# One transformer layer: attention, layer norms and a gated feed-forward network

A Trainium2 kernel in raw Bass for eight cores, and a series of changes to it. Each change is traced through the code, then its result is given.

The builder traces instructions into five streams, one for each engine, and `emit` gives every instruction explicit semaphore waits and one increment. Sixteen blocks of 512 rows are projected to K and V, and four of them to Q, while attention for the first query tile and the row statistics of x are interleaved with them. For the other three query tiles, K, V and Q return from DRAM through `kring`, `vring` and `qring`. `merge` interleaves those attention steps with the output projection, the layer norms and the feed-forward items according to item weights, and calls `tick` once per item to run delayed steps. Buffers share one SBUF slab at fixed offsets, three PSUM banks go round through `fq`, and free-lists of tokens such as `rfree`, `io_free` and `kr_free` order each reuse.

## The inputs

The reference program's inputs, by name, type and shape, before any split over the cores:

~~~text
L0_attn_x: float32 [2, 8192, 1024]
L0_attn_Wq: float32 [1024, 1024]
L0_attn_Wk: float32 [1024, 1024]
L0_attn_Wv: float32 [1024, 1024]
L0_attn_Wo: float32 [1024, 1024]
L0_ffn_w1_w: float32 [4096, 1024]
L0_ffn_w1_s: float32 [4096]
L0_ffn_w2_w: float32 [4096, 1024]
L0_ffn_w2_s: float32 [4096]
L0_ffn_h1_w: float32 [4096, 4096]
L0_ffn_h1_s: float32 [4096]
L0_ffn_h2_w: float32 [4096, 4096]
L0_ffn_h2_s: float32 [4096]
L0_ffn_w3_w: float32 [1024, 4096]
L0_ffn_w3_s: float32 [1024]
~~~

## The kernel

This version passes the check below. Parts that the changes do not touch are left out, as marked.

~~~python
import numpy as np
from contextlib import ExitStack
import concourse.bass as bass
import concourse.mybir as mybir
from concourse.bass_utils import run_bass_kernel_spmd
F32 = mybir.dt.float32
BF16 = mybir.dt.bfloat16
AF = mybir.ActivationFunctionType
ALU = mybir.AluOpType
D, NH, DH, NCD, DHID, NCH = 1024, 16, 64, 8, 4096, 32
S_ALL, T_OWN = 8192, 2048
QT = 512
NQT = T_OWN // QT
BLK = 512
NBLK = S_ALL // BLK
NKC = S_ALL // 128
CK = 1024
NCK = S_ALL // CK
EPS_LN = 1e-5
EPS_ATT = 1e-6
ATT_SCALE = DH ** -0.5
INV_SQRT2 = 0.7071067811865476
WO0, W12_0, H1_0, H2_0, W3_0, NWB = 0, 2, 18, 50, 82, 90
ENGS = ("pe", "act", "dve", "sy", "gp")
class Item:
    def __init__(self, cost, fn, blk=None, last=False):
        self.w, self.fn, self.blk, self.last = cost, fn, blk, last
class Builder:
    def __init__(self):
        self.nc = bass.Bass("TRN2", target_bir_lowering=False)
        self.ctx = ExitStack()
        self.streams = {e: [] for e in ENGS}
        self.sems, self.cnt = {}, {}
        self.waited = {e: {} for e in ENGS}
    def sem(self, name):
        self.sems[name] = self.ctx.enter_context(self.nc.semaphore(name))
        self.cnt[name] = 0
        return name
    def emit(self, eng, fn, waits=(), inc=None, n=1):
# ... lines 40 to 49 left out
        def closure(e, fn=fn, wl=wl, h=h, n=n):
            for hw, v in wl:
                e.wait_ge(hw, v)
            fn(e).then_inc(h, n)
        self.streams[eng].append(closure)
        return (inc, self.cnt[inc])
    def dma(self, eng, dst, src, sem, waits=()):
        return self.emit(eng, lambda e: e.dma_start(dst, src), waits, inc=sem, n=16)
    def act(self, out, in_, func, waits, **more):
        return self.emit("act", lambda e: e.activation(out, in_, func, **more), waits)
    def now(self, *engs):
        return [(s, self.cnt[s]) for s in engs if self.cnt[s] > 0]
    def put_off(self, ticks, fn):
        self.steps.append((self.ticks + ticks, fn))
    def tick(self):
        self.ticks += 1
        due = [fn for t, fn in self.steps if t <= self.ticks]
        self.steps = [(t, fn) for t, fn in self.steps if t > self.ticks]
        for fn in due:
            fn()
    def place(self, name, cols, dtype, off_kb, parts=128):
        off = int(off_kb * 1024)
        t = self.nc.alloc_sbuf_tensor_at(name, [parts, cols], dtype, offset=self.base + off)
        return t
    def tensors(self):
        nc = self.nc
        def din(n, s):
            return nc.dram_tensor(n, s, F32, kind="ExternalInput").ap()
        self.xT = din("xT", [NBLK, 128, NCD * BLK])
        self.xr = din("xr", [NKC, 128, D])
        self.wqkv = {n: din(n, [128, NCD * D]) for n in ("wq", "wk", "wv")}
        self.wb = din("wb", [NWB, 128, 4096])
        self.s1, self.s2 = din("s1", [128, NCH]), din("s2", [128, NCH])
        self.hs1, self.hs2 = din("hs1", [128, NCH]), din("hs2", [128, NCH])
        self.s3 = din("s3", [128, NCD])
        self.ident = din("ident", [128, 128])
        self.out = nc.dram_tensor("out", [NQT, NCD, 128, QT], F32, kind="ExternalOutput").ap()
        self.K_sc = nc.dram_tensor("K_sc", [NCD, 128, S_ALL], BF16).ap()
        self.V_sc = nc.dram_tensor("V_sc", [NCD, 128, S_ALL], BF16).ap()
        self.Q_sc = nc.dram_tensor("Q_sc", [NQT, NCD, 128, QT], BF16).ap()
        self.y1_sc = nc.dram_tensor("y1_sc", [NQT, NCD, 128, QT], F32).ap()
        self.slab = self.ctx.enter_context(nc.sbuf_tensor("slab", [128, 207 * 1024], mybir.dt.uint8))
        self.base = nc.sbuf_base - 207 * 1024
        P = self.place
# ... lines 94 to 107 left out
        def sm(name, cols, dtype=F32):
            nonlocal small
            t = P(name, cols, dtype, small)
            small += -(-cols * (4 if dtype == F32 else 2) // 32) * 32 / 1024
            return t
# ... lines 113 to 115 left out
        self.rk, self.rv = sm("rk", NKC), sm("rv", NKC)
        self.s1b, self.s2b = sm("s1b", NCH), sm("s2b", NCH)
        self.hs1b, self.hs2b = sm("hs1b", NCH), sm("hs2b", NCH)
        self.he1, self.he2 = sm("he1", NCH), sm("he2", NCH)
        self.hh1, self.hh2 = sm("hh1", NCH), sm("hh2", NCH)
        self.s3b = sm("s3b", 8)
        self.epsl = sm("epsl", 8)
# ... lines 123 to 141 left out
        self.stgA = P("stgA", NCD * D, F32, b + 120)
        self.io = [P(f"io{i}", QT, F32, b + 2 * i) for i in range(4)]
        self.y1b = P("y1b", NCD * QT, BF16, b + 8)
        self.ln2 = P("ln2", NCD * QT, BF16, b + 8)
        self.wring = [P(f"wring{i}", 4096, BF16, b + 16 + 8 * i) for i in range(3)]
        self.tmp = [P(f"tmp{i}", QT, F32, b + 40 + 2 * i) for i in range(4)]
        self.asq = P("asq", NCD * 2 * QT, BF16, b + 48)
        self.y1 = P("y1", NCD * QT, F32, b + 48)
        self.kring = [P(f"kring{i}", CK, BF16, b + 64 + 2 * i) for i in range(4)]
        self.fb1 = P("fb1", NCH * QT, BF16, b + 72)
        self.fb2 = P("fb2", NCH * QT, BF16, b + 104)
        self.f = P("f", NCD * QT, BF16, b + 104)
        self.fsq = P("fsq", NCD * QT, BF16, b + 112)
        self.tmp += [P(f"tmp{i}", QT, F32, b + 136 + 2 * (i - 4)) for i in (4, 5)]
        self.y1sq = [P(f"y1sq{i}", QT, BF16, b + (140 + i if i < 4 else 156 + i)) for i in range(NCD)]
        self.vring = [P(f"vring{i}", CK, BF16, b + 144 + 2 * i) for i in range(4)]
        self.lnm = [P(f"lnm{i}", QT, F32, b + 152 + 2 * i) for i in range(2)]
        self.lnr = [P(f"lnr{i}", QT, F32, b + 156 + 2 * i) for i in range(2)]
        self.rsx = P("rsx", QT, F32, b + 154)
        self.xs = [P(f"xs{i}", QT, F32, b + (64 if i < 4 else 136) + 2 * i) for i in range(NCD)]
        self.qst8 = [P(f"qst8_{i}", QT, BF16, 12 + i) for i in range(8)]
        ps = lambda n, c: self.ctx.enter_context(nc.psum_tensor(n, [128, c], F32))
        self.psS = ps("psS", 2048)
        self.psO = ps("psO", 512)
        self.psF = [ps(f"psF{i}", 512) for i in range(3)]
    def semaphores(self):
        names = ["pe", "act", "dve", "gp", "ld_c", "ld_wf0", "ld_wf1", "ld_wf2", "ld_wf3", "ld_wv0", "ld_wv1", "ld_wv2",
                 "ld_wv3", "ld_wq0", "ld_wq1", "ld_wq2", "ld_wq3",
                 "ld_x0", "ld_x1", "ld_r0", "ld_r1", "ld_w0", "ld_w1", "ld_w2",
                 "ld_k0", "ld_k1", "ld_k2", "ld_k3", "ld_v0", "ld_v1", "ld_v2", "ld_v3", "ld_q0", "ld_q1",
                 "ld_i0", "ld_i1", "ld_i2", "ld_i3", "st_k0", "st_k1", "st_v0", "st_v1", "st_q0", "st_q1", "st_q2", "st_q3", "st_q4", "st_q5", "st_q6", "st_q7", "st_y",
                 "st_o0", "st_o1", "st_o2", "st_o3"]
        for s in names:
            self.sem(s)
    def bank(self):
        i = self.fq.pop(0)
        return i, self.f_free[i]
    def give(self, i, waits):
        self.f_free[i] = list(waits)
        self.fq.append(i)
    def tslot(self):
        i = self.tn % 6
        self.tn += 1
        return i, self.t_free[i]
    def start(self):
        E = self.emit
        self.fq, self.f_free = [0, 1, 2], [[], [], []]
        E("gp", lambda e: e.memset(self.onesb[:], 1.0))
        E("gp", lambda e: e.memset(self.onesf[:], 1.0))
        self.ones_ok = [E("gp", lambda e: e.memset(self.epsl[:], EPS_LN))]
        self.xfree = [[], []]
        self.load_x(0)
        toks = {}
        quarter = [slice(i * 2 * D, (i + 1) * 2 * D) for i in range(4)]
        toks["wk"] = [self.dma("sy", self.stgA[:, sl], self.wqkv["wk"][:, sl], f"ld_wf{i}")
                      for i, sl in enumerate(quarter)]
        self.rfree = [[], []]
        self.xr_tok = {}
        toks["wv"] = [self.dma("sy", self.stgB[:, sl], self.wqkv["wv"][:, sl], f"ld_wv{i}")
                      for i, sl in enumerate(quarter)]
        for t in range(2):
            self.load_r(t)
        for src, dst in ((self.s1, self.s1b), (self.s2, self.s2b), (self.hs1, self.hs1b),
                         (self.hs2, self.hs2b), (self.ident, self.idt)):
            self.dma("sy", dst[:], src, "ld_c")
        self.c_ok = [self.dma("sy", self.s3b[:], self.s3, "ld_c")]
        self.w_ok["wk"] = self.fold(self.stgA, self.wbf["wk"], toks["wk"], 0)
        toks["wq"] = [self.dma("sy", self.stgA[:, sl], self.wqkv["wq"][:, sl], f"ld_wq{i}", self.w_ok["wk"])
                      for i, sl in enumerate(quarter)]
        self.load_x(1, toks["wv"][-1:])
        items = self.proj_items(0)
        for it in items[:4]:
            it.fn()
        self.w_ok["wv"] = self.fold(self.stgB, self.wbf["wv"], toks["wv"], 1)
        for i, it in enumerate(items[4:8]):
            self.stats_tile(i)
            it.fn()
        self.stats_rows(0, 4)
        self.vfree = [list(self.w_ok["wv"]), list(self.w_ok["wv"])]
        for i, it in enumerate(items[8:16]):
            it.fn()
            if i % 2:
                self.stats_tile(4 + i // 2)
            if i == 3:
                self.w_ok["wq"] = self.fold(self.stgA, self.wbf["wq"], toks["wq"], 0)
        for i, it in enumerate(items[16:]):
            it.fn()
            if i % 2 and i < 8:
                self.stats_tile(8 + i // 2)
        self.stats_rows(4, 12)
        for src, e_, h_ in ((self.hs1b, self.he1, self.hh1), (self.hs2b, self.he2, self.hh2)):
            E("dve", lambda e, s=src, d=e_: e.tensor_scalar_mul(d[:], s[:], INV_SQRT2), self.c_ok)
            E("dve", lambda e, s=src, d=h_: e.tensor_scalar_mul(d[:], s[:], 0.5), self.c_ok)
# ... lines 235 to 252 left out
    def load_x(self, b, waits=()):
        p = b % 2
        src = self.xT[b if b < NBLK else b - NBLK + 2]
        self.xtok[b] = self.dma("gp", self.xTb[p][:], src, f"ld_x{p}", self.xfree[p] + list(waits))
    def load_r(self, t):
        p = t % 2
        self.xr_tok[t] = self.dma("sy", self.xrb[p][:], self.xr[t], f"ld_r{p}", self.rfree[p])
    def stats_tile(self, t):
        p = t % 2
        E = self.emit
# ... lines 263 to 277 left out
    def proj_items(self, pos):
        E = self.emit
# ... lines 280 to 283 left out
        def k_item(oc):
            bk, fw = self.bank()
            def mm(e):
                for ic in range(NCD):
                    i = e.matmul(self.psF[bk][:], self.wbf["wk"][:, ic * D + oc * 128: ic * D + oc * 128 + 128],
                                 x[:, ic * BLK:(ic + 1) * BLK], start=(ic == 0), stop=(ic == NCD - 1))
                return i
# ... lines 291 to 294 left out
            if oc == NCD - 1:
                self.k_ok[b] = [d]
                dst = bass.AP(self.K_sc.tensor, b * BLK, [[S_ALL, 128], [128 * S_ALL, NCD], [1, BLK]])
                src = bass.AP(self.kblk[p], 0, [[NCD * BLK, 128], [BLK, NCD], [1, BLK]])
                self.k_st[b] = self.dma("sy", dst, src, f"st_k{p}", [d])
        def v_item(tk, oh):
            bk, fw = self.bank()
            tg = b * 4 + tk
            def mm(e):
                for ic in range(NCD):
                    i = e.matmul(self.psF[bk][:], x[:, ic * BLK + tk * 128: ic * BLK + tk * 128 + 128],
                                 self.wbf["wv"][:, ic * D + oh * 512: ic * D + oh * 512 + 512],
                                 start=(ic == 0), stop=(ic == NCD - 1))
                return i
# ... lines 309 to 337 left out
            def mm(e):
                for ic in range(NCD):
                    i = e.matmul(self.psF[bk][:], self.wbf["wq"][:, ic * D + oc * 128: ic * D + oc * 128 + 128],
                                 x[:, ic * BLK:(ic + 1) * BLK], start=(ic == 0), stop=(ic == NCD - 1))
                return i
# ... lines 343 to 369 left out
    def x_done(self, b):
        self.xfree[b % 2] = self.now("pe")
        if b + 2 < NBLK + 2:
            self.load_x(b + 2)
    def att_batch(self, kt, koff, k_w, vt, voff, v_w, q_ap, q_w, kcg, first, last, add, done, evac=None,
                  rs=None):
        E = self.emit
# ... lines 377 to 381 left out
            def mm(e, j=j):
                for h in range(2):
                    i = e.matmul(self.psS[:, j * 1024 + h * 512: j * 1024 + h * 512 + 512],
                                 kt[h * 64:h * 64 + 64, koff + j * 128: koff + j * 128 + 128],
                                 q_ap[h * 64:h * 64 + 64], start=True, stop=True)
                return i
# ... lines 388 to 425 left out
    def att_close(self):
        prev, self.pend = self.pend, None
        if prev is not None:
            prev()
    def adds(self, dst, fresh):
        def add(wt, sig):
            E = self.emit
# ... lines 433 to 438 left out
    def normalise(self, hp, sums, s_w, o_src, o_w, more=None):
        E = self.emit
        st = {}
        def high():
            st["a"] = self.act(self.rhi[:], sums, AF.Copy, s_w + self.rh_free)
        def low():
            st["d"] = E("dve", lambda e: e.tensor_tensor(self.rlo[:], sums, self.rhi[:], ALU.subtract),
                        [st["a"]] + self.rh_free)
            self.acc_w = [st["a"], st["d"]]
        def total():
            bk, fw = self.bank()
            def mm(e):
                for h in range(2):
                    for s, r in enumerate((self.rhi, self.rlo)):
                        i = e.matmul(self.psF[bk][h * 64:h * 64 + 64, :], self.onesb[:, 0:64],
                                     r[:, h * 512:h * 512 + 512], start=(s == 0), stop=(s == 1))
                return i
# ... lines 456 to 475 left out
    def att0_block(self, b):
        E = self.emit
        p = b % 2
        end = b == NBLK - 1
        for hp in range(NCD):
# ... lines 481 to 484 left out
            def plus(s, ps, t):
                if b == 0:
                    return E("dve", lambda e: e.tensor_copy(s, ps[:]), [t] + self.acc_w)
                return E("dve", lambda e: e.tensor_tensor(s, s, ps[:], ALU.add), [t])
# ... lines 489 to 497 left out
            def done(t, d, hp=hp):
                if d is not None:
                    self.rs_tok[hp] = [d]
# ... lines 501 to 525 left out
            for g in range(2):
                if end and g == 0 and not on_pe:
                    a = self.act(self.rhi[:], dst, AF.Copy, self.rs_tok[hp] + self.rh_free)
                    d = E("dve", lambda e, dst=dst: e.tensor_tensor(self.rlo[:], dst, self.rhi[:], ALU.subtract),
                          [a] + self.rh_free)
                    self.hl_ok = [a, d]
                kc = b * 4 + g * 2
                add = None if on_pe or end else self.adds(dst, b == 0 and g == 0)
                t = self.att_batch(self.kblk[p], hp * BLK + g * 256, self.k_ok[b], self.vblk[p], hp * BLK + g * 256,
                                   self.v_ok[b], self.q0[:, hp * QT:(hp + 1) * QT], self.q0_ok, kc,
                                   g == 0, g == 1, add, done, evac if g == 1 else None,
                                   (g == 0, g == 1 and on_pe) if end else None)
                self.kfree[p] = [t, self.k_st[b]]
                yield
    def chunk_order(self):
        for q in range(1, NQT):
            for hp in range(NCD):
                for ck in range(NCK):
                    yield q, hp, ck
    def load_kv(self, kind):
# ... lines 546 to 550 left out
        s = n % 4
        ring, src, free = ((self.kring, self.K_sc, self.kr_free) if kind == "k" else
                           (self.vring, self.V_sc, self.vr_free))
        st = self.k_st if kind == "k" else self.v_st
        b1 = (ck + 1) * CK // BLK - 1
        w = free[s] + [st[b1], st[b1 - 1]]
        self.kv_tok[kind, n] = self.dma("sy", ring[s][:], src[hp, :, ck * CK:(ck + 1) * CK], f"ld_{kind}{s}", w)
    def load_q(self, n):
        if n >= (NQT - 1) * NCD:
            return
        q, hp = 1 + n // NCD, n % NCD
        self.q_tok[n] = self.dma("sy", self.qring[n % 2][:], self.Q_sc[q, hp], f"ld_q{n % 2}",
                                 self.qr_free[n % 2] + sum(self.qst_free, []))
    def att_rest(self, n_pe):
        n = 0
        for c, (q, hp, ck) in enumerate(self.chunks):
# ... lines 567 to 569 left out
            for g in range(4):
# ... lines 571 to 573 left out
                def done(t, d, c=c, s=s, g=g, last=last, hp=hp, acc=acc, qn=qn, close=(n == n_pe)):
# ... lines 575 to 578 left out
                    if g == 3:
                        self.vr_free[s] = [t]
                        self.load_kv("v")
                    if last:
# ... lines 583 to 592 left out
                if g == 3:
                    self.kr_free[s] = [t]
                    self.load_kv("k")
                if last:
# ... lines 597 to 599 left out
    def load_w(self):
        if not self.w_order or not self.w_slots:
            return
        blk = self.w_order.pop(0)
        s = self.w_slots.pop(0)
        t = self.dma("gp", self.wring[s][:], self.wb[blk[1]], f"ld_w{s}", self.wr_free[s])
        self.w_at[blk] = (s, t)
    def w_use(self, blk):
        s, t = self.w_at[blk]
        return self.wring[s], [t]
    def w_done(self, blk):
        s, _ = self.w_at.pop(blk)
        self.wr_free[s] = self.now("pe")
        self.w_slots.append(s)
        self.load_w()
    def ln_items(self, a_of, sq_of, ready, k, lag, load):
        E = self.emit
        def sums():
            b0, w0 = self.bank()
            b1, w1 = self.bank()
            def mm(src, bk):
                def fn(e):
                    for c in range(NCD):
                        i = e.matmul(self.psF[bk][:], self.onesb[:], src(c), start=(c == 0), stop=(c == NCD - 1))
                    return i
                return fn
            t0 = E("pe", mm(a_of, b0), ready() + w0)
            t1 = E("pe", mm(sq_of, b1), ready() + w1)
            self.ln_pe = [t1]
            m, r = self.lnm[k], self.lnr[k]
            self.ln_ok[k] = None
            st = {}
            def small():
                d = E("dve", lambda e: e.tensor_scalar_mul(m[:], self.psF[b0][:], 1.0 / D), [t0] + self.mr_free[k])
                self.give(b0, [d])
                d = E("dve", lambda e: e.tensor_mul(r[:], m[:], m[:]), [d])
                d = E("dve", lambda e: e.scalar_tensor_tensor(r[:], self.psF[b1][:], 1.0 / D, r[:],
                                                              ALU.mult, ALU.subtract), [t1, d])
                self.give(b1, [d])
                st["d"] = d
            def rstd():
                a = self.act(r[:], r[:], AF.Ln, [st["d"]], bias=self.epsl[:, 0:1])
                a = self.act(r[:], r[:], AF.Exp, [a], scale=-0.5)
                self.ln_ok[k] = [a, st["d"]]
            if lag:
                self.put_off(lag, small)
            else:
                small()
            self.put_off(lag + 1, rstd)
            load()
        def all_steps():
            while self.ln_ok[k] is None:
                self.tick()
        self.ln_ready[k] = all_steps
        return [Item(16, sums)]
    def chain_items(self, q):
        E = self.emit
        items = []
        A = lambda c: self.asq[:, c * 1024: c * 1024 + 512]
        SQ = lambda c: self.asq[:, c * 1024 + 512: c * 1024 + 1024]
        xt_of = {}
        end = q == NQT - 1
        xs = (lambda c: self.xs[c]) if end else (lambda c: self.io[c % 4])
        def load_all():
            for c in range(NCD):
                xt_of[c] = self.dma("sy", self.xs[c][:], self.xT[q, :, c * QT:(c + 1) * QT],
                                    f"ld_{'kv'[c // 4]}{c % 4}", self.kr_free[c % 4] + self.vr_free[c % 4])
        def load(c):
            if c < NCD and not end:
                i = c % 4
                xt_of[c] = self.dma("sy", self.io[i][:], self.xT[q, :, c * QT:(c + 1) * QT], f"ld_i{i}",
                                    self.io_free[i])
        def wo_item(oc):
            assert self.n_norm == NCD * (q + 1), (q, self.n_norm)
            blk = (q, WO0 + oc // 4)
            wt, ww = self.w_use(blk)
            bk, fw = self.bank()
            def mm(e):
                for ic in range(NCD):
                    i = e.matmul(self.psF[bk][:], wt[:, (oc % 4) * 1024 + ic * 128:(oc % 4) * 1024 + ic * 128 + 128],
                                 self.obuf[:, ic * QT:(ic + 1) * QT], start=(ic == 0), stop=(ic == NCD - 1))
                return i
            t = E("pe", mm, ww + self.ob_ok + fw)
            if oc == 0 and end:
                load_all()
            if oc % 4 == 3:
                self.w_done(blk)
            def out():
                a = self.act(A(oc), self.psF[bk][:], AF.Copy, [t] + self.asq_free)
                a = self.act(SQ(oc), self.psF[bk][:], AF.Square, [t])
                self.give(bk, [a])
                self.a_ok = [a]
            self.put_off(1, out)
            if oc == NCD - 1:
                self.ob_free = [t]
        for oc in range(NCD):
            items.append(Item(8, lambda oc=oc: wo_item(oc), (q, WO0 + oc // 4), oc % 4 == 3))
        items += self.ln_items(A, SQ, lambda: self.a_ok, 0, 1, lambda: [load(c) for c in range(4)])
        def y_item(c):
            i = c % 4
            if c == 0:
                self.ln_ready[0]()
            xt = xt_of[c]
            ts, tw = self.tslot()
            tt = self.tmp[ts]
            y = self.y1[:, c * QT:(c + 1) * QT]
            d = E("dve", lambda e: e.tensor_sub(tt[:], A(c), self.lnm[0][:]), self.ln_ok[0] + tw)
            d = E("dve", lambda e: e.tensor_mul(tt[:], tt[:], self.lnr[0][:]), [d])
            d = E("dve", lambda e: e.tensor_add(y, tt[:], xs(c)[:]), [d, xt] + self.ln_pe)
            self.t_free[ts] = [d]
            self.io_free[i] = [d]
            self.mr_free[0] = [d]
            load(c + 4)
            self.y_st = d if end else self.dma("sy", self.y1_sc[q, c], y, "st_y", [d])
            def copies():
                a = self.act(self.y1b[:, c * QT:(c + 1) * QT], y, AF.Copy, [d] + self.w12_pe)
                a = self.act(self.y1sq[c][:], y, AF.Square, [d])
                self.y_ok[c] = [a]
            if c == 0:
                self.y_ok = {}
            self.put_off(2, copies)
        for c in range(NCD):
            items.append(Item(3, lambda c=c: y_item(c)))
        def all_y():
            while len(self.y_ok) < NCD:
                self.tick()
            return self.y_ok[NCD - 1]
        items += self.ln_items(lambda c: self.y1b[:, c * QT:(c + 1) * QT],
                               lambda c: self.y1sq[c][:], all_y, 0, 1, lambda: None)
        def l_item(c):
            if c == 0:
                self.ln_ready[0]()
            ts, tw = self.tslot()
            tt = self.tmp[ts]
            d = E("dve", lambda e: e.tensor_sub(tt[:], self.y1[:, c * QT:(c + 1) * QT], self.lnm[0][:]),
                  self.ln_ok[0] + tw)
            d = E("dve", lambda e: e.tensor_mul(self.ln2[:, c * QT:(c + 1) * QT], tt[:], self.lnr[0][:]),
                  [d] + self.ln_pe)
            self.t_free[ts] = [d]
            self.mr_free[0] = [d]
            self.l_ok = [d]
            self.asq_free = [d, self.y_st]
            self.y_all[q] = [self.y_st]
        for c in range(NCD):
            items.append(Item(2, lambda c=c: l_item(c)))
        return items
    def w12_items(self, q):
        E = self.emit
        def item(oc):
            blk = (q, W12_0 + oc // 2)
            wt, ww = self.w_use(blk)
            off = (oc % 2) * 2048
            bks = [self.bank(), self.bank()]
            toks = []
            for k in range(2):
                def mm(e, k=k):
                    for ic in range(NCD):
                        i = e.matmul(self.psF[bks[k][0]][:],
                                     wt[:, off + k * 1024 + ic * 128: off + k * 1024 + ic * 128 + 128],
                                     self.ln2[:, ic * QT:(ic + 1) * QT], start=(ic == 0), stop=(ic == NCD - 1))
                    return i
                toks.append(E("pe", mm, ww + self.l_ok + bks[k][1]))
            if oc % 2 == 1:
                self.w_done(blk)
            s, sw = self.tslot()
            u, uw = self.tslot()
            ba, bb = bks[0][0], bks[1][0]
            a = self.act(self.tmp[s][:], self.psF[ba][:], AF.Sigmoid, [toks[0]] + sw, scale=self.s1b[:, oc:oc + 1])
            d = E("dve", lambda e: e.scalar_tensor_tensor(self.tmp[u][:], self.psF[ba][:], self.s1b[:, oc:oc + 1],
                                                          self.tmp[s][:], ALU.mult, ALU.mult), [a] + uw)
            self.t_free[s] = [d]
            self.give(ba, [d])
            d = E("dve", lambda e: e.scalar_tensor_tensor(
                self.fb1[:, oc * QT:(oc + 1) * QT], self.psF[bb][:], self.s2b[:, oc:oc + 1], self.tmp[u][:],
                ALU.mult, ALU.mult), [toks[1], d] + self.fb1_free)
            self.t_free[u] = [d]
            self.give(bb, [d])
            self.fb1_tok[oc] = [d]
            self.w12_pe = [toks[1]]
        return [Item(6, lambda oc=oc: item(oc), (q, W12_0 + oc // 2), oc % 2 == 1) for oc in range(NCH)]
    def h_items(self, q, which):
        E = self.emit
        base, src, dst, he, hh = ((H1_0, self.fb1, self.fb2, self.he1, self.hh1) if which == 1 else
                                  (H2_0, self.fb2, self.fb1, self.he2, self.hh2))
        items = []
        st = {}
        def item(oc, part):
            blk = (q, base + oc)
            wt, ww = self.w_use(blk)
            if part == 0:
                st["bk"], st["fw"] = self.bank()
            bk = st["bk"]
            rdy = (self.fb1_tok if which == 1 else self.fb2_tok)[part * 8 + 7]
            def mm(e):
                for ic in range(part * 8, part * 8 + 8):
                    i = e.matmul(self.psF[bk][:], wt[:, ic * 128:(ic + 1) * 128], src[:, ic * QT:(ic + 1) * QT],
                                 start=(ic == 0), stop=(ic == NCH - 1))
                return i
            t = E("pe", mm, ww + rdy + (st["fw"] if part == 0 else []))
            if part < 3:
                return
            self.w_done(blk)
            hold = {}
            def erf():
                s, sw = self.tslot()
                a = self.act(self.tmp[s][:], self.psF[bk][:], AF.Erf, [t] + sw, scale=he[:, oc:oc + 1])
                hold["s"], hold["a"] = s, a
            def product():
                s, (u, uw) = hold["s"], self.tslot()
                d = E("dve", lambda e: e.scalar_tensor_tensor(self.tmp[u][:], self.tmp[s][:], 1.0, self.psF[bk][:],
                                                              ALU.add, ALU.mult), [hold["a"]] + uw)
                self.t_free[s] = [d]
                self.give(bk, [d])
                hold["u"], hold["d"] = u, d
            def scaled():
                u = hold["u"]
                w = self.fin_w if which == 1 else []
                a = self.act(dst[:, oc * QT:(oc + 1) * QT], self.tmp[u][:], AF.Copy, [hold["d"]] + w,
                             scale=hh[:, oc:oc + 1])
                self.t_free[u] = [a]
                (self.fb2_tok if which == 1 else self.fb1_tok)[oc] = [a]
            for k, fn in enumerate((erf, product, scaled)):
                self.put_off(k + 1, fn)
        for oc in range(NCH):
            for part in range(4):
                items.append(Item(8, lambda oc=oc, part=part: item(oc, part), (q, base + oc), part == 3))
        return items
    def w3_items(self, q):
        E = self.emit
        items = []
        st = {}
        def item(oc, part):
            blk = (q, W3_0 + oc)
            wt, ww = self.w_use(blk)
            if part == 0:
                st["bk"], st["fw"] = self.bank()
            bk = st["bk"]
            rdy = self.fb1_tok[part * 8 + 7]
            def mm(e):
                for ic in range(part * 8, part * 8 + 8):
                    i = e.matmul(self.psF[bk][:], wt[:, ic * 128:(ic + 1) * 128], self.fb1[:, ic * QT:(ic + 1) * QT],
                                 start=(ic == 0), stop=(ic == NCH - 1))
                return i
            t = E("pe", mm, ww + rdy + (st["fw"] if part == 0 else []))
            if part < 3:
                return
            self.w_done(blk)
            self.fb1_free = [t]
            self.f_ok = None
            def out():
                a = self.act(self.f[:, oc * QT:(oc + 1) * QT], self.psF[bk][:], AF.Copy, [t],
                             scale=self.s3b[:, oc:oc + 1])
                a = self.act(self.fsq[:, oc * QT:(oc + 1) * QT], self.psF[bk][:], AF.Square, [t],
                             scale=self.s3b[:, oc:oc + 1])
                self.give(bk, [a])
                self.f_ok = [a]
            self.put_off(1, out)
        for oc in range(NCD):
            for part in range(4):
                items.append(Item(8, lambda oc=oc, part=part: item(oc, part), (q, W3_0 + oc), part == 3))
        return items
    def final_items(self, q):
        E = self.emit
        F = lambda c: self.f[:, c * QT:(c + 1) * QT]
        yt_of = {}
        end = q == NQT - 1
        def load(c):
            if c < NCD and not end:
                yt_of[c] = self.dma("sy", self.io[c % 4][:], self.y1_sc[q, c], f"ld_i{c % 4}",
                                    self.io_free[c % 4] + self.y_all[q])
        items = self.ln_items(F, lambda c: self.fsq[:, c * QT:(c + 1) * QT], lambda: self.f_ok, 1, 0,
                              lambda: [load(c) for c in range(4)])
        def item(c):
            i = c % 4
            if c == 0:
                self.ln_ready[1]()
            if c >= 2:
                load(c + 2)
            ts, tw = self.tslot()
            tt = self.tmp[ts]
            d = E("dve", lambda e: e.tensor_sub(tt[:], F(c), self.lnm[1][:]), self.ln_ok[1] + tw)
            d = E("dve", lambda e: e.tensor_mul(tt[:], tt[:], self.lnr[1][:]), [d])
            y = self.y1[:, c * QT:(c + 1) * QT] if end else self.io[i][:]
            d = E("dve", lambda e: e.tensor_add(y, tt[:], y), [d] + ([] if end else [yt_of[c]]))
            self.t_free[ts] = [d]
            self.mr_free[1] = [d]
            self.io_free[i] = [self.dma("sy", self.out[q, c], y, f"st_o{i}", [d])]
            self.fin_w = [d] + self.ln_pe
        for c in range(NCD):
            items.append(Item(3, lambda c=c: item(c)))
        return items
    def merge(self, items, att, n):
        total = sum(i.w for i in items)
        done = made = 0
        for it in items:
            it.fn()
            done += it.w
            while made < n * done // total:
                next(att)
                made += 1
            self.tick()
    def build(self):
# ... lines 902 to 904 left out
        self.r_ok = {}
        self.pend, self.steps, self.ticks = None, [], 0
        self.ln_ready = [None, None]
        self.wn = self.tn = self.idn = self.n_norm = 0
        self.s_free, self.w_free, self.o_free = [[], []], [[], [], []], []
        self.t_free = [[] for _ in range(6)]
        self.rh_free = self.rec_free = self.otmp_free = self.ob_free = []
        self.acc_w = []
        self.kfree, self.vfree = [[], []], [[], []]
        self.rb_free, self.qst_free = [], [[] for _ in range(8)]
        self.rs_tok = {}
        self.dg_free = [[], []]
        self.w_ok = {}
        self.start()
        self.acc_w = self.w_ok["wv"] + self.w_ok["wq"]
        spans = {b: (2, 4 + 4 * (b + 1), 4 + 4 * (b + 3)) for b in range(1, 13, 2)}
        spans[13] = (1, 60, 64)
        todo = []
        for b in range(1, NBLK):
            items = self.proj_items(b)
            if b in spans:
                n, t0, t1 = spans[b]
                todo = [list(range(t0, t1))[i::n] for i in range(n)]
                todo = [list(x) for x in np.array_split(np.arange(t0, t1), n)]
                rows = (t0, t1)
            if todo:
                part = todo.pop(0)
                st = [Item(1, lambda t=int(t): self.stats_tile(t)) for t in part]
                if not todo:
                    st.append(Item(1, lambda r=rows: self.stats_rows(*r)))
                out = []
                for i, it in enumerate(items):
                    out.append(it)
                    lo, hi = i * len(st) // len(items), (i + 1) * len(st) // len(items)
                    out += st[lo:hi]
                items = out
            self.merge(items, self.att0_block(b - 1), 16)
            if b == 14:
                self.chunks = list(self.chunk_order())
                self.kvn, self.kv_tok, self.q_tok = {"k": 0, "v": 0}, {}, {}
                self.kr_free = [self.rfree[0] + self.rfree[1] for _ in range(4)]
                self.vr_free = [list(self.w_ok["wq"]) for _ in range(4)]
                self.qr_free = [[], []]
                for _ in range(4):
                    self.load_kv("k")
                    self.load_kv("v")
                self.load_q(0)
                self.load_q(1)
        pd = self.now("pe")
        self.wr_free = [list(pd) for _ in range(3)]
        self.w_slots, self.w_at = [0, 1, 2], {}
        chain = [self.chain_items(q) for q in range(NQT)]
        last = [self.final_items(q) for q in range(NQT)]
        spans = []
        cur = []
        for q in range(NQT):
            cur += self.mix(self.w12_items(q), last[q - 1] if q else [], 2) + self.h_items(q, 1)
            h2, w3 = self.h_items(q, 2), self.w3_items(q)
            if q == NQT - 1:
                cur += h2 + w3 + last[q]
                break
            wo, ln_a, ys, ln_b, ls = self.parts(chain[q + 1])
            cur += h2[:92]
            spans.append(cur)
            for it in h2[100:] + w3[:24]:
                it.w = 3
            cur = h2[92:100] + wo[:4] + h2[100:104] + wo[4:] + h2[104:112] + ln_a
            cur += self.mix(h2[112:], ys, 2) + w3[:3] + ln_b + self.mix(w3[3:22], ls, 2) + w3[22:]
        spans.append(cur)
        order = []
        for it in chain[0] + sum(spans, []):
            if it.blk is not None and it.blk not in order:
                order.append(it.blk)
        self.w_order = order
        for _ in range(3):
            self.load_w()
        self.merge(self.proj_items(NBLK) + self.proj_items(NBLK + 1), self.att0_block(NBLK - 1), 16)
        n_pe = 22
        att = self.att_rest(n_pe)
        for _ in range(2):
            next(att)
# ... lines 986 to 988 left out
        self.t_free = [list(p0) for _ in range(6)]
        self.io_free = [list(p0) for _ in range(4)]
        self.mr_free = [list(p0), list(p0)]
        self.fb1_free, self.fin_w, self.w12_pe = list(p0), list(p0), list(p0)
# ... lines 993 to 998 left out
        per = NKC // 2 * NCD
        for i, part in enumerate(spans):
            self.merge(part, att, per - n_pe if i == 0 else per if i < 3 else 0)
            if i < 3:
                self.put_off(1, self.att_close)
        assert not self.steps
        self.fin = [(s, self.cnt[s]) for s in self.cnt if self.cnt[s] > 0]
    def parts(self, chain):
        return chain[:8], chain[8:9], chain[9:17], chain[17:18], chain[18:]
    def mix(self, main, side, lead):
        out = list(main[:lead])
        n, k = len(main) - lead, 0
        for i, it in enumerate(main[lead:]):
            out.append(it)
            while k < len(side) * (i + 1) // n:
                out.append(side[k])
                k += 1
        return out
    def realize(self):
        fin = [(self.sems[s], v) for s, v in self.fin]
        with self.nc.Block() as blk:
            @blk.tensor
            def _(t):
                for fn in self.streams["pe"]:
                    fn(t)
            @blk.scalar
            def _(s):
                for fn in self.streams["act"]:
                    fn(s)
            @blk.vector
            def _(v):
                for fn in self.streams["dve"]:
                    fn(v)
            @blk.sync
            def _(sy):
                for fn in self.streams["sy"]:
                    fn(sy)
                for h, v in fin:
                    sy.wait_ge(h, v)
            @blk.gpsimd
            def _(g):
                for fn in self.streams["gp"]:
                    fn(g)
        self.ctx.close()
        return self.nc
def build():
    b = Builder()
    b.build()
    return b.realize()
def lay_weights(inputs):
    f32 = lambda n: np.asarray(inputs[n], np.float32)
    def proj(W):
        return np.ascontiguousarray(W.T.reshape(NCD, 128, D).transpose(1, 0, 2).reshape(128, NCD * D))
    def blocks(W, nic, noc):
        return W.T.reshape(nic, 128, noc, 128).transpose(2, 1, 0, 3).reshape(noc, 128, nic * 128)
    wo = blocks(f32("L0_attn_Wo"), NCD, NCD)
    w1 = blocks(f32("L0_ffn_w1_w"), NCD, NCH)
    w2 = blocks(f32("L0_ffn_w2_w"), NCD, NCH)
    wb = np.empty((NWB, 128, 4096), np.float32)
    for g in range(2):
        wb[WO0 + g] = wo[4 * g:4 * g + 4].transpose(1, 0, 2).reshape(128, 4096)
    for g in range(16):
        wb[W12_0 + g] = np.stack([w1[2 * g], w2[2 * g], w1[2 * g + 1], w2[2 * g + 1]], 1).reshape(128, 4096)
    wb[H1_0:H1_0 + 32] = blocks(f32("L0_ffn_h1_w"), NCH, NCH)
    wb[H2_0:H2_0 + 32] = blocks(f32("L0_ffn_h2_w"), NCH, NCH)
    wb[W3_0:W3_0 + 8] = blocks(f32("L0_ffn_w3_w"), NCH, NCD)
    col = lambda n, k: np.ascontiguousarray(f32(n).reshape(k, 128).T)
    return {
        "wq": proj(f32("L0_attn_Wq")), "wk": proj(f32("L0_attn_Wk")), "wv": proj(f32("L0_attn_Wv")), "wb": wb,
        "s1": col("L0_ffn_w1_s", NCH), "s2": col("L0_ffn_w2_s", NCH),
        "hs1": col("L0_ffn_h1_s", NCH), "hs2": col("L0_ffn_h2_s", NCH), "s3": col("L0_ffn_w3_s", NCD),
        "ident": np.eye(128, dtype=np.float32),
    }
def lay_inputs(inputs):
# ... lines 1073 to 1075 left out
    for c in range(8):
        b, q = c // 4, c % 4
        xc = np.roll(x[b], -q * T_OWN, axis=0)
        m = {"xT": np.ascontiguousarray(xc.reshape(NBLK, BLK, NCD, 128).transpose(0, 3, 2, 1)).reshape(
                 NBLK, 128, NCD * BLK),
             "xr": np.ascontiguousarray(xc).reshape(NKC, 128, D)}
# ... lines 1082 to 1095 left out
~~~

## The check

Each version is built for the chip and then run in the instruction-level simulator with its race detector on. The run must end, and the outputs must be finite and agree with the reference within bounds. A version can fail by a data race (a PSUM bank conflict among them), a semaphore race, a deadlock, NaN or inf, wrong values, a read of memory that it has not written, or a refusal by the build. The simulator fills memory that was never written with NaN and refuses most reads of bytes that still belong to an earlier tile.

## Change 1, to the kernel above

This one passes the check and is taken as given; a later change starts from it.

~~~diff
--- before.py
+++ after.py
@@ -158,7 +158,6 @@
         self.lnm = [P(f"lnm{i}", QT, F32, b + 152 + 2 * i) for i in range(2)]
         self.lnr = [P(f"lnr{i}", QT, F32, b + 156 + 2 * i) for i in range(2)]
         self.rsx = P("rsx", QT, F32, b + 154)
-        self.xs = [P(f"xs{i}", QT, F32, b + (64 if i < 4 else 136) + 2 * i) for i in range(NCD)]
         self.qst8 = [P(f"qst8_{i}", QT, BF16, 12 + i) for i in range(8)]
         ps = lambda n, c: self.ctx.enter_context(nc.psum_tensor(n, [128, c], F32))
         self.psS = ps("psS", 2048)
@@ -680,8 +679,6 @@
                                  self.obuf[:, ic * QT:(ic + 1) * QT], start=(ic == 0), stop=(ic == NCD - 1))
                 return i
             t = E("pe", mm, ww + self.ob_ok + fw)
-            if oc == 0 and end:
-                load_all()
             if oc % 4 == 3:
                 self.w_done(blk)
             def out():
@@ -694,6 +691,12 @@
                 self.ob_free = [t]
         for oc in range(NCD):
             items.append(Item(8, lambda oc=oc: wo_item(oc), (q, WO0 + oc // 4), oc % 4 == 3))
+        xt_of = {}
+        def load(c):
+            if c < NCD:
+                i = c % 4
+                xt_of[c] = self.dma("sy", self.io[i][:], self.xT[q, :, c * QT:(c + 1) * QT], f"ld_i{i}",
+                                    self.io_free[i])
         items += self.ln_items(A, SQ, lambda: self.a_ok, 0, 1, lambda: [load(c) for c in range(4)])
         def y_item(c):
             i = c % 4
@@ -705,19 +708,19 @@
             y = self.y1[:, c * QT:(c + 1) * QT]
             d = E("dve", lambda e: e.tensor_sub(tt[:], A(c), self.lnm[0][:]), self.ln_ok[0] + tw)
             d = E("dve", lambda e: e.tensor_mul(tt[:], tt[:], self.lnr[0][:]), [d])
-            d = E("dve", lambda e: e.tensor_add(y, tt[:], xs(c)[:]), [d, xt] + self.ln_pe)
+            d = E("dve", lambda e: e.tensor_add(y, tt[:], self.io[i][:]), [d, xt] + self.ln_pe)
             self.t_free[ts] = [d]
             self.io_free[i] = [d]
             self.mr_free[0] = [d]
             load(c + 4)
-            self.y_st = d if end else self.dma("sy", self.y1_sc[q, c], y, "st_y", [d])
+            self.y_st = self.dma("sy", self.y1_sc[q, c], y, "st_y", [d])
             def copies():
                 a = self.act(self.y1b[:, c * QT:(c + 1) * QT], y, AF.Copy, [d] + self.w12_pe)
                 a = self.act(self.y1sq[c][:], y, AF.Square, [d])
                 self.y_ok[c] = [a]
             if c == 0:
                 self.y_ok = {}
-            self.put_off(2, copies)
+            self.put_off(1, copies)
         for c in range(NCD):
             items.append(Item(3, lambda c=c: y_item(c)))
         def all_y():
@@ -776,7 +779,7 @@
             self.give(bb, [d])
             self.fb1_tok[oc] = [d]
             self.w12_pe = [toks[1]]
-        return [Item(6, lambda oc=oc: item(oc), (q, W12_0 + oc // 2), oc % 2 == 1) for oc in range(NCH)]
+        return [Item(10, lambda oc=oc: item(oc), (q, W12_0 + oc // 2), oc % 2 == 1) for oc in range(NCH)]
     def h_items(self, q, which):
         E = self.emit
         base, src, dst, he, hh = ((H1_0, self.fb1, self.fb2, self.he1, self.hh1) if which == 1 else
@@ -862,9 +865,8 @@
         E = self.emit
         F = lambda c: self.f[:, c * QT:(c + 1) * QT]
         yt_of = {}
-        end = q == NQT - 1
         def load(c):
-            if c < NCD and not end:
+            if c < NCD:
                 yt_of[c] = self.dma("sy", self.io[c % 4][:], self.y1_sc[q, c], f"ld_i{c % 4}",
                                     self.io_free[c % 4] + self.y_all[q])
         items = self.ln_items(F, lambda c: self.fsq[:, c * QT:(c + 1) * QT], lambda: self.f_ok, 1, 0,
@@ -879,11 +881,10 @@
             tt = self.tmp[ts]
             d = E("dve", lambda e: e.tensor_sub(tt[:], F(c), self.lnm[1][:]), self.ln_ok[1] + tw)
             d = E("dve", lambda e: e.tensor_mul(tt[:], tt[:], self.lnr[1][:]), [d])
-            y = self.y1[:, c * QT:(c + 1) * QT] if end else self.io[i][:]
-            d = E("dve", lambda e: e.tensor_add(y, tt[:], y), [d] + ([] if end else [yt_of[c]]))
+            d = E("dve", lambda e: e.tensor_add(self.io[i][:], tt[:], self.io[i][:]), [d, yt_of[c]])
             self.t_free[ts] = [d]
             self.mr_free[1] = [d]
-            self.io_free[i] = [self.dma("sy", self.out[q, c], y, f"st_o{i}", [d])]
+            self.io_free[i] = [self.dma("sy", self.out[q, c], self.io[i][:], f"st_o{i}", [d])]
             self.fin_w = [d] + self.ln_pe
         for c in range(NCD):
             items.append(Item(3, lambda c=c: item(c)))
@@ -917,8 +918,7 @@
         self.w_ok = {}
         self.start()
         self.acc_w = self.w_ok["wv"] + self.w_ok["wq"]
-        spans = {b: (2, 4 + 4 * (b + 1), 4 + 4 * (b + 3)) for b in range(1, 13, 2)}
-        spans[13] = (1, 60, 64)
+        spans = {1: (2, 12, 28), 3: (4, 28, 44), 7: (4, 44, 64)}
         todo = []
         for b in range(1, NBLK):
             items = self.proj_items(b)
@@ -939,7 +939,7 @@
                     out += st[lo:hi]
                 items = out
             self.merge(items, self.att0_block(b - 1), 16)
-            if b == 14:
+            if b == 12:
                 self.chunks = list(self.chunk_order())
                 self.kvn, self.kv_tok, self.q_tok = {"k": 0, "v": 0}, {}, {}
                 self.kr_free = [self.rfree[0] + self.rfree[1] for _ in range(4)]
@@ -966,8 +966,6 @@
             wo, ln_a, ys, ln_b, ls = self.parts(chain[q + 1])
             cur += h2[:92]
             spans.append(cur)
-            for it in h2[100:] + w3[:24]:
-                it.w = 3
             cur = h2[92:100] + wo[:4] + h2[100:104] + wo[4:] + h2[104:112] + ln_a
             cur += self.mix(h2[112:], ys, 2) + w3[:3] + ln_b + self.mix(w3[3:22], ls, 2) + w3[22:]
         spans.append(cur)
~~~

## Change 2, on top of change 1

This one passes the check and is taken as given; some later changes start from it.

~~~diff
--- before.py
+++ after.py
@@ -158,6 +158,7 @@
         self.lnm = [P(f"lnm{i}", QT, F32, b + 152 + 2 * i) for i in range(2)]
         self.lnr = [P(f"lnr{i}", QT, F32, b + 156 + 2 * i) for i in range(2)]
         self.rsx = P("rsx", QT, F32, b + 154)
+        self.xs = [P(f"xs{i}", QT, F32, b + (64 if i < 4 else 136) + 2 * i) for i in range(NCD)]
         self.qst8 = [P(f"qst8_{i}", QT, BF16, 12 + i) for i in range(8)]
         ps = lambda n, c: self.ctx.enter_context(nc.psum_tensor(n, [128, c], F32))
         self.psS = ps("psS", 2048)
@@ -656,18 +657,6 @@
         items = []
         A = lambda c: self.asq[:, c * 1024: c * 1024 + 512]
         SQ = lambda c: self.asq[:, c * 1024 + 512: c * 1024 + 1024]
-        xt_of = {}
-        end = q == NQT - 1
-        xs = (lambda c: self.xs[c]) if end else (lambda c: self.io[c % 4])
-        def load_all():
-            for c in range(NCD):
-                xt_of[c] = self.dma("sy", self.xs[c][:], self.xT[q, :, c * QT:(c + 1) * QT],
-                                    f"ld_{'kv'[c // 4]}{c % 4}", self.kr_free[c % 4] + self.vr_free[c % 4])
-        def load(c):
-            if c < NCD and not end:
-                i = c % 4
-                xt_of[c] = self.dma("sy", self.io[i][:], self.xT[q, :, c * QT:(c + 1) * QT], f"ld_i{i}",
-                                    self.io_free[i])
         def wo_item(oc):
             assert self.n_norm == NCD * (q + 1), (q, self.n_norm)
             blk = (q, WO0 + oc // 4)
~~~

## Change 3, on top of change 2

~~~diff
--- before.py
+++ after.py
@@ -158,7 +158,6 @@
         self.lnm = [P(f"lnm{i}", QT, F32, b + 152 + 2 * i) for i in range(2)]
         self.lnr = [P(f"lnr{i}", QT, F32, b + 156 + 2 * i) for i in range(2)]
         self.rsx = P("rsx", QT, F32, b + 154)
-        self.xs = [P(f"xs{i}", QT, F32, b + (64 if i < 4 else 136) + 2 * i) for i in range(NCD)]
         self.qst8 = [P(f"qst8_{i}", QT, BF16, 12 + i) for i in range(8)]
         ps = lambda n, c: self.ctx.enter_context(nc.psum_tensor(n, [128, c], F32))
         self.psS = ps("psS", 2048)
@@ -854,8 +853,9 @@
         E = self.emit
         F = lambda c: self.f[:, c * QT:(c + 1) * QT]
         yt_of = {}
+        end = q == NQT - 1
         def load(c):
-            if c < NCD:
+            if c < NCD and not end:
                 yt_of[c] = self.dma("sy", self.io[c % 4][:], self.y1_sc[q, c], f"ld_i{c % 4}",
                                     self.io_free[c % 4] + self.y_all[q])
         items = self.ln_items(F, lambda c: self.fsq[:, c * QT:(c + 1) * QT], lambda: self.f_ok, 1, 0,
@@ -870,10 +870,11 @@
             tt = self.tmp[ts]
             d = E("dve", lambda e: e.tensor_sub(tt[:], F(c), self.lnm[1][:]), self.ln_ok[1] + tw)
             d = E("dve", lambda e: e.tensor_mul(tt[:], tt[:], self.lnr[1][:]), [d])
-            d = E("dve", lambda e: e.tensor_add(self.io[i][:], tt[:], self.io[i][:]), [d, yt_of[c]])
+            y = self.y1[:, c * QT:(c + 1) * QT] if end else self.io[i][:]
+            d = E("dve", lambda e: e.tensor_add(y, tt[:], y), [d] + ([] if end else [yt_of[c]]))
             self.t_free[ts] = [d]
             self.mr_free[1] = [d]
-            self.io_free[i] = [self.dma("sy", self.out[q, c], self.io[i][:], f"st_o{i}", [d])]
+            self.io_free[i] = [self.dma("sy", self.out[q, c], y, f"st_o{i}", [d])]
             self.fin_w = [d] + self.ln_pe
         for c in range(NCD):
             items.append(Item(3, lambda c=c: item(c)))
~~~

The change removes the `xs` tensors and makes `final_items` of the last tile add into `y1` in place and store from it, without reloading from `y1_sc`. Two things are to be checked: whether the last tile's in-place add to `y1` is ordered after the `st_y` store that reads the same slice, and whether `y1` keeps its values from `y_item` until that add.

Each `y_item` of the last tile issues its `st_y` store of a `y1` slice on the SP queue. In the last span `final_items(2)`, mixed with `w12_items(3)`, comes next and issues its `ld_i` loads on the same queue. Stores and loads both span 128 partitions, so each uses all 16 DMA engines. The Trainium skill's page "DMA: Bandwidth & Descriptors" states that when a later descriptor of one queue on one engine completes, an earlier one has finished reading. VectorE waits for `yt_of[c]` in tile 2's adds, and the last tile's adds follow them on that in-order engine. The stores have therefore finished reading `y1` before the in-place add writes it.

`y1` occupies b + 48 to b + 64 and shares these bytes with `asq`. `asq` is written only by `out` in `wo_item`, and `chain[3]` is the last chain, so no such write follows its `y_item`. `tmp3` ends at b + 48 and `kring` starts at b + 64. The add waits for the preceding VectorE result `d`, and its store for the add, so each slice holds `y` until it is used.

Verdict: it passes the check.

Result: the version passed the check.

## Change 4, to the kernel above

~~~diff
--- before.py
+++ after.py
@@ -776,7 +776,7 @@
             self.give(bb, [d])
             self.fb1_tok[oc] = [d]
             self.w12_pe = [toks[1]]
-        return [Item(6, lambda oc=oc: item(oc), (q, W12_0 + oc // 2), oc % 2 == 1) for oc in range(NCH)]
+        return [Item(10, lambda oc=oc: item(oc), (q, W12_0 + oc // 2), oc % 2 == 1) for oc in range(NCH)]
     def h_items(self, q, which):
         E = self.emit
         base, src, dst, he, hh = ((H1_0, self.fb1, self.fb2, self.he1, self.hh1) if which == 1 else
~~~

The change raises the cost of each item in `w12_items` from 6 to 10, which shifts how `merge` interleaves attention steps with the feed-forward items. Two things are to be checked: whether `fq` holds a free bank at every `bank()` call in the new order, and whether `n_norm` has reached `NCD * (q + 1)` before each `wo_item` runs.

`fq` starts as `[0, 1, 2]`. A `w12_items` item takes two banks and calls `self.give` for both before it returns, so the one bank that `total` takes still fits beside it. `h_items` holds at most two banks, until `product` runs, and `w3_items` one. The tight spots are `ln_a` and `ln_b`, whose `sums` take two banks while an h2 or w3 item holds the third. The weights of the second and third spans now each add up to 2540, and 277 of that lies up to and including `ln_b`, so 256 × 277 // 2540 = 27 attention steps have run. A head pair takes 256 / 8 = 32 steps, so no new normalisation asks for a bank there.

`merge` calls `tick` once per item, whatever its weight. The last attention step of each tile still falls on the last item of its span, and the eight items of `h2[92:100]` still give eight ticks before `wo[0]`. By the last `wo_item`, 256 × 140 // 2540 = 14 steps have run, fewer than 32, so no head pair of the next tile can push `n_norm` past `NCD * (q + 1)`.

Verdict: it passes the check.

Result: the version passed the check.

## Change 5, to the kernel above

~~~diff
--- before.py
+++ after.py
@@ -939,7 +939,7 @@
                     out += st[lo:hi]
                 items = out
             self.merge(items, self.att0_block(b - 1), 16)
-            if b == 14:
+            if b == 12:
                 self.chunks = list(self.chunk_order())
                 self.kvn, self.kv_tok, self.q_tok = {"k": 0, "v": 0}, {}, {}
                 self.kr_free = [self.rfree[0] + self.rfree[1] for _ in range(4)]
~~~

The change starts the first `load_kv` and `load_q` calls after block 12 of the projection loop instead of after block 14. Two things are to be checked: whether every `stats_tile` and `load_r` use of `xrb` precedes the `kring` loads that take `rfree` as their waits, and whether the `k_st` and `v_st` tokens of the first four chunks exist by then.

`spans` gives tiles 52 to 59 to blocks 11 and 12, and `spans[13] = (1, 60, 64)` leaves tiles 60 to 63 to block 13. `start` calls `self.load_r(t)` for tiles 0 and 1 before any `stats_tile`, so the two `xrb` buffers are filled two tiles ahead. Even tiles go to `xrb[0]` on `ld_r0`: tile 58 is load 30, at 480, and tile 60 is load 31, at 496. After block 12, `rfree[0]` is the release of tile 58, whose load is covered by 480. `kr_free` is built from `rfree`, so the first `kring` load waits for that release and for nothing that covers tile 60's load into the same bytes. Both are DMAs on the SP queue, and the Trainium skill's page "DMA: Bandwidth & Descriptors" says that such writes are not ordered by their queue.

The first four chunks have `ck` 0 to 3, so `b1` is at most 7, and the `k_st` and `v_st` tokens of blocks 0 to 7 exist by block 12.

The write of `kring[0]` thus races the load of `xrb[0]`, and block 13 still has to read that buffer.

Verdict: it fails with a data race.

Result: the version failed with a data race.

~~~text
RaceCondition: Single-core race (core 0)
WRITE(kring0_110) without proper synchronization with prior op WRITE(xrb0_80) that updates ld_r0 to 496, but this WRITE only waited on ld_r0 >= 480. Both are SDMA packets (numbered per (queue, engine) ring, over the whole run, in the order their producers registered them): prior is packets on HWDGE queue of SP (qSPDynamicHW) engines 0,1,2,3,4,5,6,7,8,9,10,11,12,13,14,15 (#111 on engine 0); current is packets on HWDGE queue of SP (qSPDynamicHW) engines 0,1,2,3,4,5,6,7,8,9,10,11,12,13,14,15 (#114 on engine 0): same ring (engine 0), but no packet from #111 up to (not including) #114 carries DMB o [cut]
[cut]
~~~

## Change 6, on top of change 2

~~~diff
--- before.py
+++ after.py
@@ -158,7 +158,6 @@
         self.lnm = [P(f"lnm{i}", QT, F32, b + 152 + 2 * i) for i in range(2)]
         self.lnr = [P(f"lnr{i}", QT, F32, b + 156 + 2 * i) for i in range(2)]
         self.rsx = P("rsx", QT, F32, b + 154)
-        self.xs = [P(f"xs{i}", QT, F32, b + (64 if i < 4 else 136) + 2 * i) for i in range(NCD)]
         self.qst8 = [P(f"qst8_{i}", QT, BF16, 12 + i) for i in range(8)]
         ps = lambda n, c: self.ctx.enter_context(nc.psum_tensor(n, [128, c], F32))
         self.psS = ps("psS", 2048)
@@ -928,7 +927,7 @@
                     out += st[lo:hi]
                 items = out
             self.merge(items, self.att0_block(b - 1), 16)
-            if b == 12:
+            if b == 14:
                 self.chunks = list(self.chunk_order())
                 self.kvn, self.kv_tok, self.q_tok = {"k": 0, "v": 0}, {}, {}
                 self.kr_free = [self.rfree[0] + self.rfree[1] for _ in range(4)]
@@ -955,6 +954,8 @@
             wo, ln_a, ys, ln_b, ls = self.parts(chain[q + 1])
             cur += h2[:92]
             spans.append(cur)
+            for it in h2[100:] + w3[:24]:
+                it.w = 3
             cur = h2[92:100] + wo[:4] + h2[100:104] + wo[4:] + h2[104:112] + ln_a
             cur += self.mix(h2[112:], ys, 2) + w3[:3] + ln_b + self.mix(w3[3:22], ls, 2) + w3[22:]
         spans.append(cur)
~~~

The change removes the `xs` tensors, moves the first `load_kv` calls back to `b == 14`, and sets weight 3 on `h2[100:]` and `w3[:24]` in the spans. Two things are to be checked: whether `fq` has a free bank at every `bank()` call under the new `merge` order, and whether the first `kring` and `vring` loads follow all uses of the memory they overlay.

With weight 3 on `h2[100:]` and `w3[:24]`, the second and third spans each add up to 2540. `ln_a` and `ln_b` each take two of the three banks in `fq` while an h2 or w3 item holds the third. The weight through `ln_b` is 64 + 32 + 12 + 32 + 24 + 16 + 72 + 9 + 16 = 277, so 256 × 277 // 2540 = 27 attention steps have run by then. A head pair needs 256 / 8 = 32, so no new `total` asks for a bank there. Elsewhere `w12_items` returns its two banks inside the item, h items hold at most two and w3 items one, which leaves one for `total`.

In the version it starts from, the span `7: (4, 44, 64)` ends the statistics in block 10, so after block 14 `rfree` holds the final releases of both `xrb` buffers, and `kr_free` waits for them. `vring` covers b + 144 to b + 152, the end of `stgA`, which starts at b + 120 and is 32 KB long. The last reader of `stgA` is the fold of `wq`, and `vr_free` is `list(self.w_ok["wq"])`. Both rings therefore start on released memory.

Verdict: it passes the check.

Result: the version passed the check.
